# A change to a kernel

A Trainium2 kernel in raw Bass. Each change is traced through the code before it is run; then its result is given, and at the end why.

## The inputs

The reference program's inputs, by name, type and shape:

~~~text
x: float32 [16, 224, 512]
ctx_1024: float32 [16, 750, 512]
ctxb_2048x32: float32 [16, 750, 32]
g_xattn: float32 [1]
g_ffn: float32 [1]
L0_xattn_Wq: float32 [512, 512]
L0_xattn_bq: float32 [512]
L0_xattn_Wk: float32 [512, 512]
L0_xattn_bk: float32 [512]
L0_xattn_Wv: float32 [512, 512]
L0_xattn_bv: float32 [512]
L0_xattn_Wo: float32 [512, 512]
L0_xattn_bo: float32 [512]
L0_ffn_router_w: float32 [512, 16]
L0_ffn_wg_r: float32 [16, 512, 128]
L0_ffn_wu_r: float32 [16, 512, 128]
L0_ffn_wd_r: float32 [16, 128, 512]
L0_ffn_wg_s: float32 [2, 512, 256]
L0_ffn_wu_s: float32 [2, 512, 256]
L0_ffn_wd_s: float32 [2, 256, 512]
~~~

## The kernel

This version passes the check below. Parts that the changes do not touch are left out, as marked.

~~~python
from contextlib import ExitStack
import concourse.bass as bass
from concourse import mybir
F32 = mybir.dt.float32
F32R = mybir.dt.float32r
BF16 = mybir.dt.bfloat16
I32 = mybir.dt.int32
U32 = mybir.dt.uint32
ACT = mybir.ActivationFunctionType
ALU = mybir.AluOpType
AX = mybir.AxisListType
P = 128
B, L, D = 16, 224, 512
S, NF = 750, 32
H, DH = 16, 32
DC = D // P
HC = H // DC
QT, QW = 2, L // 2
KT, KW = 6, S // 6
T = B * L
# ... lines 21 to 23 left out
SCORE_SCALE = float(DH) ** -0.5
HALF_N = (512, S - 512)
HALF_K = (376, S - 376)
E_R = 16
XT0, XT1, Q0, Q1, K0 = 0, 1, 2, 3, 4
VALUES = (12, 13, 14, 15, 17, 19)
YT, LOGITS = (16, 18), 20
ITEMS = 21
def item(n, i):
    if isinstance(n, int) and n == 0:
# ... lines 34 to 44 stand in the diff
    q_dram = nc.dram_tensor("q_parts", (B, DC, HC, 2, DH, L), F32, kind="Internal").ap()
    energy_dram = nc.dram_tensor("energy", (B, S), F32, kind="Internal").ap()
    gate_dram = nc.dram_tensor("gate", (B, S), F32, kind="Internal").ap()
    es = ExitStack()
    with es:
        def sb(name, shape, dt=F32):
            return es.enter_context(nc.sbuf_tensor(name, shape, dt))
        def ps(name, shape):
            return es.enter_context(nc.psum_tensor(name, shape, F32))
        def sem(name):
            return es.enter_context(nc.semaphore(name))
# ... lines 56 to 78 left out
        rw_sb = sb("rw_sb", [P, DC, E_R])
        logit_sb = sb("logit_sb", [QW, QT, E_R])
# ... lines 81 to 177 left out
        def _(sp):
# ... lines 179 to 185 left out
            def load_gate(n):
                sp.dma_start(gate_b[:, :], gate_dram[bass.ds(n, 1), :].broadcast_to([P, S])).then_inc(gate_loaded, 16)
# ... lines 188 to 231 left out
            sp.dma_start(g_col[:, :], g_xattn.rearrange("(a n) -> a n", a=1).broadcast_to([P, 1])).then_inc(tabs_in, 16)
# ... lines 233 to 235 left out
            sp.dma_start(bo_t[:, :], bo.rearrange("(a n) -> a n", a=1).broadcast_to([P, D])).then_inc(tabs_in, 16)
# ... lines 237 to 242 left out
            def batch(b, first, last):
                n = b + 1
                if not last:
                    sp.wait_ge(proj_done, item(b, XT1) + 1)
# ... lines 247 to 250 left out
                    sp.wait_ge(proj_read, PRE["proj_read"] + item(b, VALUES[0]))
# ... lines 252 to 287 left out
        def _(pool):
# ... lines 289 to 303 left out
            def split_remainder(n, i):
# ... lines 305 to 308 left out
                else:
                    c, half = divmod(i - 2, 2)
                    at, w = half * HALF_K[0], HALF_K[half]
                    remainder(k_lo[:, c, at:at + w], fresh[:, 0:w], k_hi[:, c, at:at + w]).then_inc(lo_done, 1)
# ... lines 313 to 335 left out
            def batch(b, first, last):
# ... lines 337 to 354 left out
                nc.gpsimd.tensor_tensor(x_res[:, :, :], x_res[:, :, :],
                                        bo_t[0:QW, :].unsqueeze(1).broadcast_to([QW, QT, D]), ALU.add).then_inc(res_ready, 1)
# ... lines 357 to 368 left out
        def _(act):
# ... lines 370 to 374 left out
            act.dma_start(gate_b[:, :], gate_dram[0:1, :].broadcast_to([P, S])).then_inc(gate_loaded, 16)
# ... lines 376 to 391 left out
            def copy_values(n, kt):
                act.wait_ge(proj_done, item(n, VALUES[kt]) + 1)
                act.activation(v_sb[0:KW, kt, :], proj[0:KW, :], ACT.Copy).then_inc(proj_read, 1)
            def split_high(n, i, first):
                act.wait_ge(proj_read, PRE["proj_read"] + item(n, Q0 + i) + 1)
# ... lines 397 to 401 left out
                else:
                    c, half = divmod(i - 2, 2)
                    at, w = half * HALF_K[0], HALF_K[half]
                    if not first:
                        act.wait_ge(k_stacked[c % 2], K_SET * (2 * n + c // 2 - 1))
                    act.activation(k_hi[:, c, at:at + w], fresh[:, 0:w], ACT.Copy).then_inc(hi_done, 1)
# ... lines 408 to 414 left out
            def batch(b, first, last):
                n = b + 1
                for h in range(H):
# ... lines 418 to 420 left out
                    elif h:
                        copy_flipped(b, h - 1, (0, 1))
                        exponentials(b, h)
                    if h in VALUE_HEADS:
# ... lines 425 to 431 stand in the diff
                copy_flipped(b, H - 1)
                if not last:
                    split_high(n, SPLITS - 1, False)
                    exponentials(n, 0)
                    copy_values(n, 0)
            batch(0, True, False)
            with act.Fori(1, B - 1) as b:
                batch(b, False, False)
            batch(B - 1, False, True)
            store_cols(B - 1, item(B, 0) + QT - 1)
        @block.vector
        def _(dve):
            links = [0]
            def link(ins, base=0):
                links[0] += 1
                ins.then_inc(dve_chain, 1)
                dve.wait_ge(dve_chain, base + links[0])
# ... lines 449 to 452 left out
            for i, (s, count) in enumerate(given):
                nc.vector.memset(token[:, i:i + 1], 0.0).then_inc(s, count)
            def norm_statistics(rows, p, base):
# ... lines 456 to 460 left out
                nc.vector.tensor_scalar(var_eps[:, :], moments[:, :, 1], EPS, None, ALU.add).then_inc(var_ready, 1)
            def norm_factor(p, base):
# ... lines 463 to 465 left out
                link(nc.vector.tensor_scalar(newton[:, :], newton[:, :], -0.5, 1.5, ALU.mult, ALU.add), base)
                link(nc.vector.tensor_tensor(rstd[:, :], rstd0[:, :], newton[:, :], ALU.mult), base)
            def normalize(rows, done):
                for t in range(QT):
                    nc.vector.tensor_scalar(rows[:, t, :], rows[:, t, :], moments[:, t, 0:1], rstd[:, t:t + 1],
                                            ALU.subtract, ALU.mult).then_inc(done, 1)
# ... lines 472 to 484 left out
            def copy_result(k, t):
                dve.wait_ge(proj_done, k + 1)
                nc.vector.tensor_copy(out_t[:, :, t * QW:(t + 1) * QW],
                                      proj[:, 0:DC * QW].rearrange("p (c q) -> p c q", c=DC)).then_inc(proj_read, 1)
            def copy_logits(k, m):
                dve.wait_ge(proj_done, k + 1)
                dve.wait_ge(logits_stored, PRE["logits_stored"] + m * 16)
                nc.vector.tensor_copy(logit_sb[:, :, :].rearrange("p t e -> p (t e)"), proj[0:QW, 0:QT * E_R])\
                    .then_inc(proj_read, 1)
            def ctx_high(n, d, first):
                ring = d % 2
                dve.wait_ge(raw_in[ring], 16 * (2 * n + d // 2 + 1))
                if not first:
                    dve.wait_ge(proj_done, item(n, 0))
                nc.vector.tensor_copy(ctx_hi[:, d, :], ctx_raw[:, ring, :]).then_inc(ctx_hi_done, 1)
            def copy_xt(n, t):
                dve.wait_ge(proj_done, item(n, XT0 + t) + 1)
                nc.vector.tensor_copy(xn_t[:, :, t * QW:(t + 1) * QW],
                                      proj[:, 0:DC * QW].rearrange("p (c q) -> p c q", c=DC)).then_inc(proj_read, 1)
            def read_split(n, i):
                dve.wait_ge(proj_done, item(n, Q0 + i) + 1)
# ... lines 506 to 512 left out
                else:
                    c, half = divmod(i - 2, 2)
                    at, w = half * HALF_K[0], HALF_K[half]
                    if i == 2:
                        dve.wait_ge(gate_loaded, n * 16 + 16)
                    nc.vector.scalar_tensor_tensor(fresh[:, 0:w], proj[:, 0:w], bk_col[:, c:c + 1],
                                                   gate_b[:, at:at + w], ALU.add, ALU.mult).then_inc(proj_read, 1)
# ... lines 520 to 545 left out
            nc.vector.tensor_reduce(out_t[0:B * KT, 0, 0:KW],
                                    flat_t[0:B * KT, 0:KW * NF].rearrange("p (t f) -> p t f", f=NF),
                                    axis=AX.X, op=ALU.add, apply_absolute_value=True).then_inc(energy_summed, 1)
# ... lines 549 to 553 left out
            for t in range(QT):
                copy_xt(0, t)
            dve.wait_ge(energy_in, 16)
            link(nc.vector.tensor_reduce(e_max[:, :], gate_b[0:B, :], axis=AX.X, op=ALU.max))
            link(nc.vector.tensor_scalar(e_max[:, :], e_max[:, :], 1.0 / NF, 1e-8, ALU.mult, ALU.add))
# ... lines 559 to 561 left out
            nc.vector.tensor_scalar(gate_b[0:B, :], gate_b[0:B, :], GATE_LOW, SCORE_SCALE, ALU.add, ALU.mult)\
# ... lines 563 to 568 left out
            for i in range(2, SPLITS):
# ... lines 570 to 573 left out
                if i == 6:
# ... lines 575 to 577 left out
                    link(nc.vector.tensor_tensor(bo_t[:, :], pv[:, :], bo_t[:, :], ALU.add))
# ... lines 579 to 581 left out
            def batch(b, first, last):
                n = b + 1
                base = setup_links if first else setup_links + b * BATCH_LINKS - NORM_LINKS
                links[0] = 0
                for h in range(H):
                    if h and h % HC == 0:
# ... lines 588 to 600 stand in the diff
                        result_statistics(b - 1, 2 * b, base)
                    if h == 1 and not first:
                        normalize_result(b - 1, 2 * b, base)
                    if not last:
                        if h == 2:
# ... lines 606 to 623 stand in the diff
                    read_split(n, SPLITS - 1)
                normalize_output(b, DC - 1, first, base)
                if not last:
                    maxima(n, 0)
                dve.wait_ge(res_ready, b + 1)
                for t in range(QT):
                    dve.wait_ge(out_done, b * QT + t + 1)
                    nc.vector.scalar_tensor_tensor(x_res[:, t, :], flip[t][0:QW, :], tanh_g[0:QW, :], x_res[:, t, :],
                                                   ALU.mult, ALU.add).then_inc(res_done, 1)
                return links[0]
            batch(0, True, False)
            with dve.Fori(1, B - 1) as b:
# ... lines 636 to 641 left out
            for t in range(QT):
                copy_result(item(B, 0) + t, t)
            copy_logits(item(B, 0) + QT, B - 1)
        @block.tensor
        def _(pe):
# ... lines 647 to 649 left out
            def transpose_x(n, t):
                take_proj(item(n, XT0 + t))
                pe.wait_ge(xn_ready, n * QT + t + 1)
                for c in range(DC):
                    ins = nc.tensor.transpose(proj[:, c * QW:(c + 1) * QW], x_in[:, t, c * P:(c + 1) * P],
                                              ident[0:QW, 0:QW])
                ins.then_inc(proj_done, 1)
            def transpose_result(k, m, t):
                take_proj(k)
                pe.wait_ge(xn2_ready, m * QT + t + 1)
                for c in range(DC):
                    ins = nc.tensor.transpose(proj[:, c * QW:(c + 1) * QW], x_res[:, t, c * P:(c + 1) * P],
                                              ident[0:QW, 0:QW])
                ins.then_inc(proj_done, 1)
            def route(k):
                take_proj(k)
                for t in range(QT):
                    for c in range(DC):
                        ins = nc.tensor.matmul(proj[0:QW, t * E_R:(t + 1) * E_R], out_t[:, c, t * QW:(t + 1) * QW],
                                               rw_sb[:, c, :], start=(c == 0), stop=(c == DC - 1))
                ins.then_inc(proj_done, 1)
# ... lines 671 to 678 left out
            def project_k(n, i):
                c, half = divmod(i, 2)
                at, w = half * HALF_K[0], HALF_K[half]
# ... lines 682 to 701 left out
            def scores(b, h):
# ... lines 703 to 707 left out
                for t in range(QT):
                    pe.wait_ge(exped[t], PRE["exped"] + b * H + h)
                    at = 0
# ... lines 711 to 735 left out
            def attend(b, c):
# ... lines 737 to 741 left out
                if c == 0:
                    pe.wait_ge(proj_read, PRE["proj_read"] + item(b, ITEMS))
# ... lines 744 to 746 left out
                for kt in range(KT):
                    for j in range(HC):
                        at = (c * HC + j) * DH
                        ins = nc.tensor.matmul(pv[j * DH:(j + 1) * DH, 0:L], v_sb[0:KW, kt, at:at + DH],
# ... lines 751 to 764 left out
            for i in range(2 * DC):
# ... lines 766 to 768 left out
                if i < DC:
                    ins = nc.tensor.matmul(pv[:, :], bv_col[:, i:i + 1].broadcast_to([P, P]), wo_sb[:, i, :],
# ... lines 771 to 774 left out
            project_v(0, 0)
            scores(0, 0)
            def batch(b, first, last):
                n = b + 1
# ... lines 779 to 803 stand in the diff
                flip_probs(b, H - 1, (1, 2))
                attend(b, DC - 1)
                if not last:
# ... lines 807 to 811 left out
            with pe.Fori(1, B - 1) as b:
                batch(b, False, False)
            batch(B - 1, False, True)
            for t in range(QT):
                transpose_result(item(B, 0) + t, B - 1, t)
            route(item(B, 0) + QT)
TOP, MID = 2, 128
# ... lines 819 to 821 left out
GT = 4
GROUPS, GTOK = NTK // GT, GT * QW
BATCHES = GT // QT
SLOT_TILES = TOP * T // P + E_R
ASTEP = 4
MAX_TILES = T // P
def experts_phase(nc, x1, xn_rows, xn_cols, logits, g_ffn, w_gu, w_d, ws_gu, ws_d, out):
    y_slots = nc.dram_tensor("y_slots", (SLOT_TILES * P, D), F32, kind="Internal").ap()
    outer = ExitStack()
    with outer:
        def sb(name, shape, dt=F32):
            return outer.enter_context(nc.sbuf_tensor(name, shape, dt))
# ... lines 834 to 837 left out
        xc = sb("xc", [P, DC, GTOK])
        xc_parts = sb("xc_parts", [P, 2, DC, GTOK], F32R)
        xc_in = outer.enter_context(nc.semaphore("xc_in"))
        xc_ready = outer.enter_context(nc.semaphore("xc_ready"))
# ... lines 842 to 845 left out
        with inner:
            def sbi(name, shape, dt=F32):
                return inner.enter_context(nc.sbuf_tensor(name, shape, dt))
            gu_sb = sbi("gu_sb", [P, E_R, DC, GATE_UP])
# ... lines 850 to 852 left out
            tile_expert = sbi("tile_expert", [P, SLOT_TILES], I32)
            prev_expert = sbi("prev_expert", [P, SLOT_TILES], I32)
            routed_in = inner.enter_context(nc.semaphore("routed_in"))
            assign_slots(nc, logits, g_ffn, w_gu, w_d, ws_gu, ws_d, shared, gu_sb, d_sb, ident2, routed_in,
                         tanh_g2, weight, slot_i, slot_token, tile_expert, prev_expert, xc)
            routed_experts(nc, xn_rows, xn_cols, y_slots, gu_sb, d_sb, ident2, slot_token, tile_expert, prev_expert,
                           routed_in, xc, xc_parts, xc_in, xc_ready)
        shared_and_combine(nc, x1, xn_cols, y_slots, shared, tanh_g2, weight, slot_i, xc, xc_parts, xc_in, xc_ready, out)
def assign_slots(nc, logits, g_ffn, w_gu, w_d, ws_gu, ws_d, shared, gu_sb, d_sb, ident2, routed_in,
                 tanh_g2, weight, slot_i, slot_token, tile_expert, prev_expert, xc):
    es = ExitStack()
    with es:
        def sb(name, shape, dt=F32):
            return es.enter_context(nc.sbuf_tensor(name, shape, dt))
        def sem(name):
            return es.enter_context(nc.semaphore(name))
        PAD_T, PAD_E = NTK // 2, E_R // 2
# ... lines 870 to 872 left out
        logit = sb("logit", [QW, NTK, E_R])
# ... lines 874 to 876 left out
        before = sb("before", [QW, P])
        ones = sb("ones", [QW, P])
        rev = sb("rev", [QW, E_R])
        slot_iota = sb("slot_iota", [QW, P])
        tile_iota = sb("tile_iota", [P, SLOT_TILES])
        fill = sb("fill", [P, MAX_TILES])
        slot_iota_h = sb("slot_iota_h", [QW, P], BF16)
        tile_iota_h = sb("tile_iota_h", [QW, SLOT_TILES], BF16)
# ... lines 885 to 887 left out
        probs2 = sb("probs2", [QW, NTK, E_R])
        picked = sb("picked", [QW, TOP, NTK, E_R])
        any_pick = sb("any_pick", [QW, NTK, E_R])
        slot_e = sb("slot_e", [QW, NTK, E_R])
        key = sb("key", [QW, NTK, E_R])
# ... lines 893 to 895 left out
        run_t = [sb(f"run_t{i}", [P, PAD_T + NTK, E_R]) for i in range(2)]
        run_e = [sb(f"run_e{i}", [P, PAD_E + E_R]) for i in range(2)]
        expert_f = sb("expert_f", [P, SLOT_TILES])
        slot_f = sb("slot_f", [QW, TOP, NTK])
        part_i = sb("part_i", [QW, 2, TOP, NTK], I32)
        part_h = sb("part_h", [QW, 2, TOP, NTK], BF16)
        row_hot = sb("row_hot", [QW, 2, CHUNK, P], BF16)
        in_tile = sb("in_tile", [QW, 2, CHUNK, SLOT_TILES], BF16)
        space = xc[:, :, :].rearrange("p d q -> p (d q)")
        full = space[:, 0:E_R * MAX_TILES].rearrange("p (e q) -> p e q", e=E_R)
        passed = space[:, 0:SLOT_TILES * E_R].rearrange("p (q e) -> p q e", e=E_R)
        tile_hot = space.bitcast(BF16)[:, 0:2 * CHUNK * 2 * SLOT_TILES]\
            .rearrange("p (r a k q) -> p r a k q", r=2, a=CHUNK, k=2)
        table_low = sb("table_low", [P, SLOT_TILES])
        counts = es.enter_context(nc.psum_tensor("counts", [P, NTK * E_R], F32))
        earlier = es.enter_context(nc.psum_tensor("earlier", [P, NTK * E_R], F32))
        table = es.enter_context(nc.psum_tensor("table", [P, 512], F32))
        logits_in = sem("logits_in")
        gate_in = sem("gate_in")
        tanh2 = sem("tanh2")
# ... lines 916 to 919 left out
        chain3 = sem("chain3")
# ... lines 921 to 925 left out
        in_tile_ready = sem("in_tile_ready")
        row_ready = sem("row_ready")
        by_tile_ready = sem("by_tile_ready")
        by_row_ready = sem("by_row_ready")
# ... lines 930 to 934 left out
        def against(ap, width):
            return ap.unsqueeze(2).broadcast_to([QW, CHUNK, width])
        block = es.enter_context(nc.Block())
        @block.sync
        def _(sp):
            sp.dma_start(logit[:, :, :], logits).then_inc(logits_in, 16)
            sp.dma_start(g_col2[:, :], g_ffn.rearrange("(a n) -> a n", a=1).broadcast_to([P, 1])).then_inc(gate_in, 16)
# ... lines 942 to 947 left out
        def _(pool):
            def iota(dst, pattern, base=0, step=0):
                pool.iota(dst, pattern=pattern, base=base, channel_multiplier=step,
# ... lines 951 to 953 left out
            iota(rev[:, :], [[-1, E_R]], base=E_R)
            iota(slot_iota[:, :], [[1, P]])
            iota(tile_iota[:, :], [[1, SLOT_TILES]])
# ... lines 957 to 976 left out
            for n in range(CHUNKS):
                pool.wait_ge(in_tile_ready, n + 1)
                nc.gpsimd.tensor_tensor(tile_hot[0:QW, n % 2, :, 0, :], in_tile[:, n % 2, :, :],
                                        against(chunk_of(token_tile_h[:, :].unsqueeze(1).broadcast_to([QW, TOP, NTK]), n),
                                                SLOT_TILES), ALU.mult).then_inc(by_tile_ready, 1)
# ... lines 982 to 996 left out
        def _(dve):
            links = [0]
            def link(ins):
                links[0] += 1
                ins.then_inc(chain3, 1)
                dve.wait_ge(chain3, links[0])
# ... lines 1003 to 1008 left out
            nc.vector.tensor_tensor(probs2[:, :, :], logit[:, :, :], by_expert(top[:, :]), ALU.subtract).then_inc(shifted, 1)
# ... lines 1010 to 1017 left out
            for k in range(TOP):
                link(nc.vector.tensor_reduce(top_p[:, k, :], probs2[:, :, :], axis=AX.X, op=ALU.max))
                link(nc.vector.tensor_tensor(key[:, :, :], probs2[:, :, :], by_expert(top_p[:, k, :]), ALU.is_equal))
                link(nc.vector.tensor_tensor(key[:, :, :], key[:, :, :], by_token(rev[:, :]), ALU.mult))
                link(nc.vector.tensor_reduce(top[:, :], key[:, :, :], axis=AX.X, op=ALU.max))
                link(nc.vector.tensor_tensor(picked[:, k, :, :], by_token(rev[:, :]), by_expert(top[:, :]), ALU.is_equal))
                if k == 0:
                    link(nc.vector.scalar_tensor_tensor(probs2[:, :, :], picked[:, 0, :, :], -2.0, probs2[:, :, :],
                                                        ALU.mult, ALU.add))
            nc.vector.tensor_tensor(any_pick[:, :, :], picked[:, 0, :, :], picked[:, 1, :, :], ALU.add)\
                .then_inc(picks_ready, 1)
            link(nc.vector.tensor_tensor(denom[:, :], top_p[:, 0, :], top_p[:, 1, :], ALU.add))
            link(nc.vector.tensor_scalar(denom[:, :], denom[:, :], 1e-9, None, ALU.add))
            link(nc.vector.reciprocal(denom[:, :], denom[:, :]))
            link(nc.vector.tensor_tensor(weight[:, :, :], top_p[:, :, :],
                                         denom[:, :].unsqueeze(1).broadcast_to([QW, TOP, NTK]), ALU.mult))
# ... lines 1034 to 1036 left out
            link(nc.vector.tensor_copy(run_t[0][:, PAD_T:, :], counts[:, :].rearrange("p (t e) -> p t e", e=E_R)))
            at, shift = 0, 1
            while shift < NTK:
                link(nc.vector.tensor_tensor(run_t[1 - at][:, PAD_T:, :], run_t[at][:, PAD_T:, :],
                                             run_t[at][:, PAD_T - shift:PAD_T + NTK - shift, :], ALU.add))
                at, shift = 1 - at, 2 * shift
            tiles_before = run_t[at][0:QW, PAD_T - 1:PAD_T + NTK - 1, :]
            count = run_t[at][:, PAD_T + NTK - 1, :]
            link(nc.vector.tensor_tensor(full, count.unsqueeze(2).broadcast_to([P, E_R, MAX_TILES]),
                                         fill[:, :].unsqueeze(1).broadcast_to([P, E_R, MAX_TILES]), ALU.is_gt))
            link(nc.vector.tensor_reduce(run_e[0][:, PAD_E:], full, axis=AX.X, op=ALU.add))
            at, shift = 0, 1
            while shift < E_R:
                link(nc.vector.tensor_tensor(run_e[1 - at][:, PAD_E:], run_e[at][:, PAD_E:],
                                             run_e[at][:, PAD_E - shift:PAD_E + E_R - shift], ALU.add))
                at, shift = 1 - at, 2 * shift
            ends = run_e[at][:, PAD_E:]
            starts = run_e[at][0:QW, PAD_E - 1:PAD_E + E_R - 1]
            dve.wait_ge(counted, 2)
            link(nc.vector.tensor_tensor(slot_e[:, :, :], earlier[0:QW, :].rearrange("p (t e) -> p t e", e=E_R),
                                         tiles_before, ALU.add))
            link(nc.vector.scalar_tensor_tensor(slot_e[:, :, :], by_token(starts), float(P), slot_e[:, :, :],
                                                ALU.mult, ALU.add))
            for k in range(TOP):
                link(nc.vector.tensor_tensor(key[:, :, :], picked[:, k, :, :], slot_e[:, :, :], ALU.mult))
                link(nc.vector.tensor_reduce(slot_f[:, k, :], key[:, :, :], axis=AX.X, op=ALU.add))
            link(nc.vector.tensor_copy(slot_i[:, :, :], slot_f[:, :, :]))
            nc.vector.tensor_scalar(part_i[:, 0, :, :], slot_i[:, :, :], P - 1, None, ALU.bitwise_and)
# ... lines 1065 to 1077 stand in the diff
                    dve.wait_ge(hot_used, n - 1)
                nc.vector.tensor_tensor(in_tile[:, ring, :, :],
                                        tile_iota_h[:, :].unsqueeze(1).broadcast_to([QW, CHUNK, SLOT_TILES]),
                                        against(chunk_of(part_h[:, 1, :, :], n), SLOT_TILES), ALU.is_equal)\
# ... lines 1082 to 1087 stand in the diff
                                                ALU.mult, ALU.add))
        @block.tensor
        def _(pe):
            pe.wait_ge(consts3, CONSTS)
# ... lines 1092 to 1095 left out
            for n in range(CHUNKS):
                for ready in (row_ready, by_tile_ready, by_row_ready):
                    pe.wait_ge(ready, n + 1)
                for a in range(CHUNK):
                    ins = nc.tensor.matmul(table[:, 0:2 * SLOT_TILES], row_hot[:, n % 2, a, :],
                                           tile_hot[0:QW, n % 2, a, :, :].rearrange("p k q -> p (k q)"),
                                           start=(n == 0 and a == 0), stop=(n == CHUNKS - 1 and a == CHUNK - 1))
                ins.then_inc(hot_used, 1)
def load_columns(sp, xc, xn_cols, g, arrived):
# ... lines 1105 to 1119 stand in the diff
    with es:
        def sb(name, shape, dt=F32):
            return es.enter_context(nc.sbuf_tensor(name, shape, dt))
        def ps(name):
            return es.enter_context(nc.psum_tensor(name, [P, 512], F32))
        def sem(name):
            return es.enter_context(nc.semaphore(name))
        STEPS = SLOT_TILES // ASTEP
        gather_at = sb("gather_at", [P, ASTEP], I32)
        xg = sb("xg", [P, ASTEP, D])
# ... lines 1130 to 1133 left out
        y_sb = sb("y_sb", [P, ASTEP, D])
# ... lines 1135 to 1139 left out
        first_high = sem("first_high")
        spare_set = sem("spare_set")
        index_ready = sem("index_ready")
        gathered = [sem(f"gathered{k}") for k in range(ASTEP)]
# ... lines 1144 to 1152 left out
        y_stored = [sem(f"y_stored{k}") for k in range(ASTEP)]
        block = es.enter_context(nc.Block())
        def loop(engine, step):
            step(0, True, False)
            with engine.Fori(1, STEPS - 1) as i:
                step(i, False, False)
            step(STEPS - 1, False, True)
        @block.gpsimd
        def _(pool):
            pool.memset(spare[:, :], 0.0).then_inc(spare_set, 1)
            pool.wait_ge(spare_set, 1)
            def take_waits(n):
                nc.gpsimd.tensor_tensor(spare[:, n:n + 1], spare[:, 7:8], spare[:, 7:8], ALU.add).then_inc(spare_set, 1)
            def step(i, first, last):
                if not first:
                    for k in range(ASTEP):
                        pool.wait_ge(gathered[k], 16 * i)
                    pool.wait_ge(spare_set, 1 + (i - 1) * (ASTEP + 2))
                    take_waits(ASTEP)
                nc.gpsimd.tensor_copy(gather_at[:, :], slot_token[:, bass.ds(i * ASTEP, ASTEP)]).then_inc(index_ready, 1)
                pool.wait_ge(index_ready, i + 1)
                if not first:
                    take_waits(ASTEP + 1)
                for k in range(ASTEP):
                    if not first:
                        pool.wait_ge(x_turned, (i - 1) * ASTEP + k + 1)
                        take_waits(k)
                    nc.gpsimd.indirect_dma_start(xg[:, k, :], None, xn_rows,
                                                 bass.IndirectOffsetOnAxis(ap=gather_at[:, k:k + 1], axis=0))\
                        .then_inc(gathered[k], 16)
            step(0, True, False)
            with pool.Fori(1, STEPS) as i:
# ... lines 1185 to 1195 stand in the diff
        def _(act):
            def copy_y(q, k, i, first):
                act.wait_ge(y_done2, q + 1)
# ... lines 1199 to 1201 left out
            def step(i, first, last):
                for k in range(ASTEP):
                    q = i * ASTEP + k
                    act.wait_ge(gu_done, q + 1)
                    if not (first and k < 2):
                        act.wait_ge(hid2_done, q - 1)
                    act.activation(silu_g[:, k % 2, :], gu_ps[k % 2][:, 0:MID], ACT.Silu).then_inc(silu2_done, 1)
                    if k:
                        copy_y(q - 1, k - 1, i, first)
                    elif not first:
                        copy_y(q - 1, ASTEP - 1, i - 1, isinstance(i, int) and i == 1)
                if last:
                    copy_y(SLOT_TILES - 1, ASTEP - 1, i, False)
            step(0, True, False)
            step(1, False, False)
            with act.Fori(2, STEPS - 1) as i:
                step(i, False, False)
            step(STEPS - 1, False, True)
        @block.vector
        def _(dve):
# ... lines 1222 to 1232 left out
            def step(i, first, last):
                for k in range(ASTEP):
                    q = i * ASTEP + k
                    if not (first and k == 0):
                        copy_h(q - 1, (k - 1) % 2, first and k < 3)
                    if not (last and k == ASTEP - 1):
                        copy_x(q + 1, k + 1, first and k < 1)
                    dve.wait_ge(silu2_done, q + 1)
                    if not (first and k < 2):
# ... lines 1242 to 1249 stand in the diff
        @block.tensor
        def _(pe):
            def turn(q, k, i, early):
# ... lines 1253 to 1263 left out
            def gate_up(q, k, expert, chunks):
                for c in chunks:
# ... lines 1266 to 1277 left out
            def expert_of(table, q):
                return pe.value_load(table[0:1, bass.ds(q, 1)], min_val=0, max_val=E_R - 1)
            def step(i, first, last):
                expert = expert_of(tile_expert, i * ASTEP)
                for k in range(ASTEP):
                    q = i * ASTEP + k
                    pe.wait_ge(xg_t_ready, q + 1)
                    if not (first and k < 2):
                        pe.wait_ge(hid2_done, q - 1)
                    gate_up(q, k, expert, (0, 1))
                    if not (first and k == 0):
                        turn_hidden(q - 1, (k - 1) % ASTEP, first and k == 1)
                    if k == 0 and not first:
                        before = expert_of(prev_expert, q)
                    gate_up(q, k, expert, (2, 3))
                    after = expert_of(tile_expert, q + 1) if k < ASTEP - 1 else None
                    if k < ASTEP - 1:
                        turn(q + 1, k + 1, i, first and k == 0)
                    elif not last:
                        turn(q + 1, 0, i + 1, False)
                    if not (first and k == 0):
                        down(q - 1, (k - 1) % ASTEP, before, first and k < 3)
                    before, expert = expert, after
                if last:
                    turn_hidden(SLOT_TILES - 1, ASTEP - 1, False)
                    down(SLOT_TILES - 1, ASTEP - 1, before, False)
# ... lines 1304 to 1306 left out
def shared_and_combine(nc, x1, xn_cols, y_slots, shared, tanh_g2, weight, slot_i, xc, xc_parts, xc_in, xc_ready, out):
    es = ExitStack()
    with es:
        def sb(name, shape, dt=F32):
            return es.enter_context(nc.sbuf_tensor(name, shape, dt))
        def ps(name):
            return es.enter_context(nc.psum_tensor(name, [P, 512], F32))
        def sem(name):
            return es.enter_context(nc.semaphore(name))
# ... lines 1316 to 1350 left out
        def _(sp):
# ... lines 1352 to 1355 left out
            def step(g, last):
                if not last:
                    sp.wait_ge(xc_ready, DC * g + DC)
                    load_columns(sp, xc, xn_cols, g + 1, xc_in)
                for t in range(GT):
                    sp.wait_ge(bank_read, PRE4["bank_read"] + GT * g + t + 1)
                    sp.dma_start(out[bass.ds(g * GTOK + t * QW, QW), :], total[:, t, :]).then_inc(out_stored, 16)
                if not last:
                    sp.wait_ge(out_stored, 16 * (GT * g + GT))
                    load_total(g + 1)
# ... lines 1366 to 1368 left out
        def _(pool):
            pool.memset(spare2[:, :], 0.0).then_inc(spare_set2, 1)
            pool.wait_ge(spare_set2, 1)
            def take_waits(n):
                nc.gpsimd.tensor_tensor(spare2[:, n:n + 1], spare2[:, 7:8], spare2[:, 7:8], ALU.add).then_inc(spare_set2, 1)
            def step(g, first):
                if not first:
                    for t in range(GT):
                        pool.wait_ge(routed_got[t], 32 * g)
                    pool.wait_ge(spare_set2, 1 + (g - 1) * (GT + 2))
                    take_waits(GT)
                nc.gpsimd.tensor_copy(gather_at2[:, :, :], slot_i[:, :, bass.ds(g * GT, GT)]).then_inc(index_ready2, 1)
                pool.wait_ge(index_ready2, g + 1)
                if not first:
                    take_waits(GT + 1)
                for t in range(GT):
                    if not first:
                        pool.wait_ge(routed_used, GT * (g - 1) + t + 1)
                        take_waits(t)
                    for k in range(TOP):
                        nc.gpsimd.indirect_dma_start(routed[:, t, k, :], None, y_slots,
                                                     bass.IndirectOffsetOnAxis(ap=gather_at2[:, k, t:t + 1], axis=0))\
                            .then_inc(routed_got[t], 16)
# ... lines 1392 to 1395 left out
        def _(act):
            def step(g, last):
                for j in range(SC):
                    act.wait_ge(gate_done2, SC * g + j + 1)
                    act.wait_ge(hid_done3, PRE4["hid_done3"] + SC * g + j - 1)
                    act.activation(silu_s[:, j % 2, :], gate_bank[j % 2][:, 0:GTOK], ACT.Silu).then_inc(silu_done3, 1)
            loop(act, step)
        @block.vector
        def _(dve):
            links = [0]
            def link(ins, base):
                links[0] += 1
                ins.then_inc(chain4, 1)
                dve.wait_ge(chain4, base + links[0])
# ... lines 1410 to 1412 left out
            def step(g, last):
# ... lines 1414 to 1425 left out
                if not last:
                    dve.wait_ge(xc_in, 16 * BATCHES * (g + 2))
# ... lines 1428 to 1440 left out
                for t in range(GT):
                    dve.wait_ge(routed_used, GT * g + t + 1)
                    dve.wait_ge(down_done, PRE4["down_done"] + GT * g + t + 1)
                    nc.vector.scalar_tensor_tensor(total[:, t, :], down_bank[t][0:QW, :], tanh_g2[0:QW, :], total[:, t, :],
                                                   ALU.mult, ALU.add).then_inc(bank_read, 1)
# ... lines 1446 to 1450 left out
        def _(pe):
            def step(g, last):
                for j in range(SC):
                    pe.wait_ge(hid_done3, PRE4["hid_done3"] + SC * g + j - 1)
                    for bank, done, at in ((gate_bank, gate_done2, j * P), (up_bank, up_done2, MID_S + j * P)):
                        for d in range(DC):
                            if j == 0 and bank is gate_bank:
                                pe.wait_ge(xc_ready, DC * g + d + 1)
                            for n, (wp, xp) in enumerate(((shared["gu_hi"], xc_hi), (shared["gu_hi"], xc_lo),
                                                          (shared["gu_lo"], xc_hi))):
                                ins = nc.tensor.matmul(bank[j % 2][:, 0:GTOK], wp[:, d, at:at + P], xp[:, d, :],
                                                       start=(d == 0 and n == 0), stop=(d == DC - 1 and n == 2))
                        ins.then_inc(done, 1)
                for j in range(SC):
                    pe.wait_ge(parts_ready, SC * g + j + 1)
                    for t in range(GT):
                        if j == 0:
                            pe.wait_ge(bank_read, PRE4["bank_read"] + GT * (g - 1) + t + 1)
                        for n, (hp, wp) in enumerate(((hid_hi, "d_hi"), (hid_hi, "d_lo"), (hid_lo, "d_hi"))):
                            ins = nc.tensor.matmul(down_bank[t][0:QW, :], hp[:, j, t * QW:(t + 1) * QW], shared[wp][:, j, :],
                                                   start=(j == 0 and n == 0), stop=(j == SC - 1 and n == 2))
                        if j == SC - 1:
                            ins.then_inc(down_done, 1)
# ... lines 1474 to 1506 left out
def program(nc, x, ctx_t, ctxb, g_xattn, wq, bq, wk, bk, wv, bv, wo, bo,
# ... lines 1508 to 1510 left out
    xn_cols = nc.dram_tensor("xn_cols", (B, P, DC, L), F32, kind="Internal").ap()
# ... lines 1512 to 1514 left out
~~~

## The check

Each version is built for the chip and then run in the instruction-level simulator with its race detector on. The run must end, and the outputs must be finite and agree with the reference within bounds. A version can fail by a data race, a semaphore race, a deadlock, NaN or inf, wrong values, a read of memory that it has not written, or a refusal by the build. The simulator fills memory that was never written with NaN and refuses most reads of bytes that still belong to an earlier tile.

## Change 1, to the kernel above

~~~diff
--- before.py
+++ after.py
@@ -34,11 +34,11 @@
         return i - sum(j < i for j in (*YT, LOGITS))
     return n * ITEMS + i - 3
 SPLITS = 10
-RESULT_HEADS = (2, 3)
-LOGIT_HEAD = 4
+RESULT_HEADS = (3, 4)
+LOGIT_HEAD = 5
 ATTEND_HEADS = (5, 9, 13)
 VALUE_HEADS = (0, 1, 2, 3, 4)
-XT_HEAD = 5
+XT_HEADS = (5, 6)
 SPLIT_HEADS = (6, 7, 8, 10, 11, 12, 13, 14, 15)
 def attention_phase(nc, x, ctx_t, ctxb, g_xattn, wq, bq, wk, bk, wv, bv, wo, bo, router_w,
                     x1, xn_rows, xn_cols, logits):
@@ -425,7 +425,7 @@
                         copy_values(b, h + 1)
                     if h and h not in ATTEND_HEADS:
                         copy_flipped(b, h - 1, (2,))
-                    if h == LOGIT_HEAD and not first:
+                    if h == RESULT_HEADS[1] and not first:
                         store_cols(b - 1, item(b, YT[1]))
                     if not last and h in SPLIT_HEADS:
                         split_high(n, SPLIT_HEADS.index(h), False)
@@ -588,13 +588,18 @@
                         reciprocals(b, h // HC - 1, base)
                     if h:
                         maxima(b, h)
-                    if h == XT_HEAD and not last:
+                    if h in RESULT_HEADS and not first:
+                        t = RESULT_HEADS.index(h)
+                        copy_result(item(b, YT[t]), t)
+                    if h == LOGIT_HEAD and not first:
+                        copy_logits(item(b, LOGITS), b - 1)
+                    if h == XT_HEADS[0] and not last:
                         ctx_high(n, 0, False)
                         ctx_high(n, 1, False)
                     if h in ATTEND_HEADS:
                         normalize_output(b, ATTEND_HEADS.index(h), first, base)
-                    if h == XT_HEAD and not last:
-                        copy_xt(n, 0)
+                    if h == XT_HEADS[1] and not last:
+                        copy_xt(n, 1)
                     if h:
                         copy_flipped(b, h - 1)
                     if h == 0 and not first:
@@ -606,18 +611,13 @@
                             input_statistics(n, 2 * b + 1, base)
                         if h == 3:
                             normalize_input(2 * b + 1, base)
-                        if h == XT_HEAD:
-                            copy_xt(n, 1)
-                        if h == XT_HEAD + 1:
+                        if h == XT_HEADS[0]:
+                            copy_xt(n, 0)
+                        if h == XT_HEADS[1]:
                             ctx_high(n, 2, False)
                             ctx_high(n, 3, False)
                         if h in SPLIT_HEADS:
                             read_split(n, SPLIT_HEADS.index(h))
-                    if h in RESULT_HEADS and not first:
-                        t = RESULT_HEADS.index(h)
-                        copy_result(item(b, YT[t]), t)
-                    if h == LOGIT_HEAD and not first:
-                        copy_logits(item(b, LOGITS), b - 1)
                 reciprocals(b, DC - 1, base)
                 copy_flipped(b, H - 1)
                 if not last:
@@ -779,25 +779,25 @@
                 for h in range(H):
                     if h:
                         scores(b, h)
+                        if h in RESULT_HEADS and not first:
+                            t = RESULT_HEADS.index(h)
+                            transpose_result(item(b, YT[t]), b - 1, t)
+                        if h == LOGIT_HEAD and not first:
+                            route(item(b, LOGITS))
                         if h in ATTEND_HEADS:
                             attend(b, ATTEND_HEADS.index(h))
-                        if h == XT_HEAD and not last:
-                            transpose_x(n, 0)
+                        if h == XT_HEADS[1] and not last:
+                            transpose_x(n, 1)
                         flip_probs(b, h - 1, (0, 1))
                     if h in VALUE_HEADS:
                         project_v(b, h + 1)
                     elif not last:
-                        if h == XT_HEAD:
-                            transpose_x(n, 1)
+                        if h == XT_HEADS[0]:
+                            transpose_x(n, 0)
                         elif h in SPLIT_HEADS:
                             split_item(n, SPLIT_HEADS.index(h))
                     if h:
                         flip_probs(b, h - 1, (2,))
-                    if h in RESULT_HEADS and not first:
-                        t = RESULT_HEADS.index(h)
-                        transpose_result(item(b, YT[t]), b - 1, t)
-                    if h == LOGIT_HEAD and not first:
-                        route(item(b, LOGITS))
                 flip_probs(b, H - 1, (0,))
                 if not last:
                     split_item(n, SPLITS - 1)
@@ -1065,13 +1065,6 @@
             link(nc.vector.tensor_scalar(part_i[:, 1, :, :], slot_i[:, :, :], P.bit_length() - 1, None,
                                          ALU.logical_shift_right))
             link(nc.vector.tensor_copy(part_h[:, :, :, :], part_i[:, :, :, :]))
-            link(nc.vector.tensor_tensor(passed, ends.unsqueeze(1).broadcast_to([P, SLOT_TILES, E_R]),
-                                         tile_iota[:, :].unsqueeze(2).broadcast_to([P, SLOT_TILES, E_R]), ALU.is_le))
-            link(nc.vector.tensor_reduce(expert_f[:, :], passed, axis=AX.X, op=ALU.add))
-            link(nc.vector.tensor_scalar(expert_f[:, :], expert_f[:, :], float(E_R - 1), None, ALU.min))
-            nc.vector.memset(prev_expert[:, 0:1], 0)
-            nc.vector.tensor_copy(prev_expert[:, 1:], expert_f[:, 0:SLOT_TILES - 1])
-            link(nc.vector.tensor_copy(tile_expert[:, :], expert_f[:, :]))
             for n in range(CHUNKS):
                 ring = n % 2
                 if n >= 2:
@@ -1082,6 +1075,13 @@
                     .then_inc(in_tile_ready, 1)
                 nc.vector.tensor_tensor(row_hot[:, ring, :, :], slot_iota_h[:, :].unsqueeze(1).broadcast_to([QW, CHUNK, P]),
                                         against(chunk_of(part_h[:, 0, :, :], n), P), ALU.is_equal).then_inc(row_ready, 1)
+            link(nc.vector.tensor_tensor(passed, ends.unsqueeze(1).broadcast_to([P, SLOT_TILES, E_R]),
+                                         tile_iota[:, :].unsqueeze(2).broadcast_to([P, SLOT_TILES, E_R]), ALU.is_le))
+            link(nc.vector.tensor_reduce(expert_f[:, :], passed, axis=AX.X, op=ALU.add))
+            link(nc.vector.tensor_scalar(expert_f[:, :], expert_f[:, :], float(E_R - 1), None, ALU.min))
+            nc.vector.memset(prev_expert[:, 0:1], 0)
+            nc.vector.tensor_copy(prev_expert[:, 1:], expert_f[:, 0:SLOT_TILES - 1])
+            link(nc.vector.tensor_copy(tile_expert[:, :], expert_f[:, :]))
             dve.wait_ge(hot_used, CHUNKS)
             link(nc.vector.tensor_copy(table_low[:, :], table[:, SLOT_TILES:2 * SLOT_TILES]))
             link(nc.vector.scalar_tensor_tensor(slot_token[:, :], table[:, 0:SLOT_TILES], float(QW), table_low[:, :],
@@ -1105,15 +1105,15 @@
     for k in range(BATCHES):
         sp.dma_start(xc[:, :, k * L:(k + 1) * L],
                      xn_cols[bass.ds(g * BATCHES + k, 1), :, :, :].rearrange("a p c q -> p (a c) q")).then_inc(arrived, 16)
-def split_columns(nc, dve, xc, xc_parts, chain, at, xc_ready):
+def split_columns(nc, dve, xc, xc_parts, chain, at, xc_ready, chunks=range(DC)):
     high, low = xc_parts[:, 0, :, :], xc_parts[:, 1, :, :]
-    for d in range(DC + 1):
-        if d < DC:
-            nc.vector.tensor_copy(high[:, d, :], xc[:, d, :]).then_inc(chain, 1)
-        if d:
-            dve.wait_ge(chain, at + d)
-            nc.vector.tensor_tensor(low[:, d - 1, :], xc[:, d - 1, :], high[:, d - 1, :].bitcast(F32), ALU.subtract)\
-                .then_inc(xc_ready, 1)
+    ahead = 0
+    for n, d in enumerate(chunks):
+        while ahead < min(n + 2, len(chunks)):
+            nc.vector.tensor_copy(high[:, chunks[ahead], :], xc[:, chunks[ahead], :]).then_inc(chain, 1)
+            ahead += 1
+        dve.wait_ge(chain, at + n + 1)
+        nc.vector.tensor_tensor(low[:, d, :], xc[:, d, :], high[:, d, :].bitcast(F32), ALU.subtract).then_inc(xc_ready, 1)
 def routed_experts(nc, xn_rows, xn_cols, y_slots, gu_sb, d_sb, ident2, slot_token, tile_expert, prev_expert,
                    routed_in, xc, xc_parts, xc_in, xc_ready):
     es = ExitStack()
@@ -1185,11 +1185,14 @@
                 step(i, False, False)
         @block.sync
         def _(sp):
-            load_columns(sp, xc, xn_cols, 0, xc_in)
-            with sp.Fori(0, STEPS) as i:
+            def step(i):
                 for k in range(ASTEP):
                     sp.wait_ge(y_copied, i * ASTEP + k + 1)
                     sp.dma_start(y_slots[bass.ds((i * ASTEP + k) * P, P), :], y_sb[:, k, :]).then_inc(y_stored[k], 16)
+            step(0)
+            load_columns(sp, xc, xn_cols, 0, xc_in)
+            with sp.Fori(1, STEPS) as i:
+                step(i)
             for k in range(ASTEP):
                 sp.wait_ge(y_stored[k], 16 * STEPS)
         @block.scalar
@@ -1242,8 +1245,10 @@
                         dve.wait_ge(h_turned, q - 1)
                     nc.vector.tensor_tensor(hid2[:, k % 2, :], silu_g[:, k % 2, :], gu_ps[k % 2][:, MID:GATE_UP], ALU.mult)\
                         .then_inc(hid2_done, 1)
-            dve.wait_ge(xc_in, 16 * BATCHES)
-            split_columns(nc, dve, xc, xc_parts, first_high, 0, xc_ready)
+                    if last:
+                        dve.wait_ge(xc_in, 16 * BATCHES)
+                        split_columns(nc, dve, xc, xc_parts, first_high, k * DC // ASTEP, xc_ready,
+                                      range(k * DC // ASTEP, (k + 1) * DC // ASTEP))
             copy_x(0, 0, True)
             loop(dve, step)
             copy_h(SLOT_TILES - 1, ASTEP - 1, False)
~~~

### Trace

1. The diff, in order.
   - Constants: RESULT_HEADS becomes (3, 4), LOGIT_HEAD 5, and XT_HEAD becomes XT_HEADS (5, 6).
   - ACT: `store_cols` is keyed on `RESULT_HEADS[1]`.
   - DVE batch: `copy_result` and `copy_logits` move up behind `maxima`; `copy_xt(n, 0)` goes late in head 5 and `copy_xt(n, 1)` early in head 6. These touch proj, out_t, logit_sb, xn_t, proj_done and proj_read.
   - PE batch: the matching moves of `transpose_result`, `route` and `transpose_x`.
   - assign_slots, DVE: the block `passed`, `expert_f`, `prev_expert`, `tile_expert` moves from before the CHUNKS loop to after it, still before `dve.wait_ge(hot_used, CHUNKS)`.
   - split_columns: gains a `chunks` argument (xc, xc_parts, chain, xc_ready).
   - routed_experts, SP: `load_columns` comes after step(0). DVE: the split is spread over the last step.

2. Does the order of items in proj still match `item`? The PE order in a middle batch b:
   - head 0: V1 (13); head 1: V2 (14); head 2: V3 (15)
   - head 3: YT0 (16), then V4 (17); head 4: YT1 (18), then V5 (19)
   - head 5: LOGITS (20), then XT0 of n; head 6: XT1 of n, then Q0

   The numbering is 13 to 20 and then 0, 1, 2 of n, as VALUES, YT and LOGITS say. In batch 0 the YT and LOGITS items are absent, and `item(0, 19)` = 19 - 2 = 17 accounts for that. The counts agree.

3. Can the new order deadlock?
   - Head 3: PE `transpose_result` needs V3 read, which ACT does in head 2. DVE then runs `maxima(b, 3)` and `copy_result`, both behind PE work already issued.
   - Head 4: ACT's `store_cols` waits for the YT1 copy, which DVE makes after `maxima(b, 4)`. PE reaches it once ACT has read V4 in head 3. No cycle.
   - Head 5: `attend(b, 0)` waits for proj_read to cover `item(b, ITEMS)` = 21b + 18, so LOGITS must have been read. PE issues `route` before `attend`, and DVE issues `copy_logits` before `normalize_output`. Had the old DVE order stayed, this would have been a cycle; the moved lines close it.
   - Head 6: `transpose_x(n, 1)` needs `copy_xt(n, 0)`, the end of DVE's head 5. That follows `copy_flipped(b, 4)`, whose PE flips do not depend on it.

4. Are out_t and ctx_hi overwritten too early? `normalize_output` comes on DVE after `copy_logits`, which waited on `route`'s proj_done, so the route matmuls have read their operands. `ctx_high(n, 0)` waits for proj_done at `item(n, 0)` = 21b + 18, behind V5 and LOGITS. The wait on the column store inside `normalize_output` is left out; the store's own wait is by count. Chain links keep their order, since no linked instruction moved in the attention batch.

5. Does the moved `passed` block still own its memory? `space = xc[:, :, :].rearrange("p d q -> p (d q)")` is one buffer of DC * GTOK = 4 * 448 = 1792 fp32 per partition. SLOT_TILES = 2 * 3584 / 128 + 16 = 72, so `passed = space[:, 0:SLOT_TILES * E_R]` takes fp32 columns 0 to 1151, bytes 0 to 4607, on 128 partitions. `tile_hot = space.bitcast(BF16)[:, 0:2 * CHUNK * 2 * SLOT_TILES]` takes 288 * CHUNK bf16, bytes 0 to 576 * CHUNK, ring 0 in the first half. Both begin at byte 0 of xc. They alias for any CHUNK.

6. Which accesses to tile_hot are live when DVE writes `passed`? Pool writes `tile_hot[0:QW, n % 2, :, 0, :]` after `in_tile_ready` n + 1, and PE reads it in the matmul over `tile_hot[0:QW, n % 2, a, :, :]`, then increments `hot_used`. Before, `passed` was written and reduced through `link` ahead of the first `in_tile_ready`, so Pool could not start until the reduce was done.

7. Trips of the DVE loop. Trips n = 0 and 1 have no wait on hot_used. Trip n = 2 waits for hot_used 1. The last trip, N = CHUNKS - 1, waits for hot_used N - 1, which proves chunks 0 to N - 2 consumed. Chunks N - 1 and N stay open, one in each ring half, so ring 0 at byte 0 is among them. DVE then increments `in_tile_ready` and `row_ready` for N and goes straight to `link(nc.vector.tensor_tensor(passed, ...))`.

8. Could some wait stand between? The `link` calls wait only on chain3, which DVE increments itself. `dve.wait_ge(hot_used, CHUNKS)` now stands after `tile_expert`, too late. Pool's product for chunk N can begin only once `in_tile_ready` reaches N + 1, just before the `passed` write, so Pool writes, PE reads and DVE writes meet on partitions 0 to 111 of the same bytes. By the Trainium skill's big-picture page, engines run in parallel and are ordered only by semaphores. The suspicion stands: nothing orders these accesses. `passed` values in the table matmul would also corrupt slot_token, but the missing order is met first.

9. Does split_columns still count right? With chunks = range(k, k + 1) and at = k, one high copy raises first_high to k + 1, and the wait is at + 0 + 1 = k + 1. Four calls give xc_ready 4. With the default range(4), copies run two ahead and waits are at + 1 to at + 4. Both close.

10. SP in routed_experts: step(0) handles y tiles 0 to 3, the xc load follows, and steps 1 to 17 the rest, so y_stored reaches 16 * 18. DVE waits for `xc_in` at 16 * BATCHES in the last step only, long after. No cycle, and this block uses xc for nothing else.

11. Weighing: the attention reordering and the split both hold. The fault is DVE writing `passed` over tile_hot while the last two chunks are in use, unordered on every schedule. The forecast is that the race detector reports it in assign_slots, on xc, before values are compared.

Verdict before the run: it fails with a data race (chance of passing: 3 in 100).

### Result

The version failed with a data race.

~~~text
RaceCondition: Single-core race (core 0)
WRITE(xc) without proper synchronization with prior op WRITE(xc) which is Activation instruction #1311, but this WRITE is only synchronized with Activation instructions through #1310.
Prior Instruction I-5146 : ACT Activation wait:S[in_tile_ready]>=7 out=[dt.bfloat16@xc_set+72:[[3584, 112], [144, 8], [1, 72]]] in=[dt.bfloat16@in_tile_set:[[1152, 112], [1, 576]], 0, dt.float32@token_row_set:[[1, 112], [1, 1]], 0] func=ActivationFunctionType.Copy  update:S[by_row_ready]++1
Current Instruction I-5267 : DVE TensorTensor out=[dt.float32@xc_set:[[1792, 128], [1, 1152]]] in=[dt.float32@run_e0_set+8:[[24, 128], [0, 72], [1, 16]], dt.float32@tile_iota_set:[[72, 128], [1, 72], [0, 16]]] op=AluOpType.is_le  update:S[chain3]++1
~~~

## Trying a fix

Steps 7 and 8 found it: #1311, gated on `in_tile_ready` 7, fills chunk 6 in ring 0, while `passed` follows only through #1310. A repair can use disjoint bytes or an earlier `hot_used` wait; disjoint bytes keep the moved block overlapping the chunks.

~~~diff
--- before.py
+++ after.py
@@ -904,5 +904,6 @@
         space = xc[:, :, :].rearrange("p d q -> p (d q)")
         full = space[:, 0:E_R * MAX_TILES].rearrange("p (e q) -> p e q", e=E_R)
-        passed = space[:, 0:SLOT_TILES * E_R].rearrange("p (q e) -> p q e", e=E_R)
+        hot_end = 2 * CHUNK * 2 * SLOT_TILES
+        passed = space.bitcast(BF16)[:, hot_end:hot_end + SLOT_TILES * E_R].rearrange("p (q e) -> p q e", e=E_R)
         tile_hot = space.bitcast(BF16)[:, 0:2 * CHUNK * 2 * SLOT_TILES]\
             .rearrange("p (r a k q) -> p r a k q", r=2, a=CHUNK, k=2)
~~~

The message's pattern gives CHUNK 8, so `tile_hot` ends at bf16 column 2304. `passed` in bf16 ends at 3456, inside the 3584 that xc offers. Its zeros and ones are exact in bf16, and the reduce still writes fp32 `expert_f`, at most 16. No count or wait changes. The remaining risks are a build rule on the mixed dtypes and a later fault in the changed expert phase; both look small. Chance of passing: 88 in 100.

The patched version passed the check.

The run confirms the cure: with `passed` in bf16 columns 2304 to 3455, clear of `tile_hot`, the race is gone and the values agree, though the patched version was not run on a chip. No wait was added, and nothing of the change was given up, the moved block and the attention reordering included. What remains of `xc` is 128 bf16 columns per partition, so a larger CHUNK would not fit this layout.

## Why change 1 failed

The deciding rule comes from the Trainium skill's big-picture page: engines run in parallel and are ordered only by semaphores. In the first kernel the comparison and its reduce ended, through `link`, before the first `in_tile_ready`, so the shared bytes were free again when the chunks began.

A chip could be harmed too, depending on timing: `passed` can overwrite `tile_hot` before the matmuls read it, or ACT and Pool can spoil `passed` before its reduce.

The trace in hindsight. The forecast was right, and steps 5 to 8 decided it.

The trace named Pool's write, PE's read and DVE's write. The message names ACT's k = 1 write, whose line is left out, so the exact pair could not be read from the printed code; the same missing wait covers it.

Steps 3 and 4 rest partly on left-out waits in `maxima`, `normalize_output` and `flip_probs`. The patched version keeps the attention reordering, the split of `split_columns` over the last step and the later `load_columns`, and it passes, which supports all three.

To carry over. When a block that writes a scratch view is moved across a loop whose work other engines share, compute the byte ranges of every view of that buffer, and check that each access by another engine to overlapping bytes is ordered by semaphores before or after the moved block.
